# A change to a kernel

A Trainium2 kernel in raw Bass. Each change is traced through the code before it is run; then its result is given, and at the end why.

## The inputs

From the reference program:

~~~python
kernel_name = 'mk_audio_tower_d1_tok_audfeat256_r4_027551'
~~~

The reference program's inputs, by name, type and shape:

~~~text
x: float32 [128, 375, 64]
L0_tok_A_log: float32 [3, 64, 64]
L0_tok_D: float32 [3, 64]
L0_tok_W_dbc: float32 [3, 129, 64]
L0_tok_W_dt: float32 [3, 64, 1]
L0_tok_b_dt: float32 [3, 64]
L0_attn_Lambda_re: float32 [64]
L0_attn_Lambda_im: float32 [64]
L0_attn_B: float32 [64, 64, 2]
L0_attn_C: float32 [64, 64, 2]
L0_attn_D: float32 [64]
L0_attn_log_step: float32 [64, 1]
L0_ffn_router_w: float32 [32, 64]
L0_ffn_router_b: float32 [32]
L0_ffn_W1: float32 [32, 64, 16]
L0_ffn_b1: float32 [32, 16]
L0_ffn_W2: float32 [32, 16, 64]
L0_ffn_b2: float32 [32, 64]
~~~

## The kernel

This version passes the check below. Parts that the changes do not touch are left out, as marked.

~~~python
import concourse.bass as bass
from concourse import mybir
from contextlib import ExitStack
FP32 = mybir.dt.float32
BF16 = mybir.dt.bfloat16
ALU = mybir.AluOpType
ACT = mybir.ActivationFunctionType
D = 64
NS = 64
P = 128
LAYERS = 3
LENGTHS = (372, 186, 93)
W0 = 372
PAIR = 2 * W0
BANK = 512
PAIRS = D // 2
TILES_G = 4
# ... lines 18 to 27 stand in the diff
CG = 4
KB = 6
FILLS = KB // 2
COLS_Z = KB * CG * TB
EXPS_ON_JOINT_TABLE = 6
def known_below(n, limit):
    return isinstance(n, int) and n < limit
def ssm_stage(nc, io, hs, n_batch):
# ... lines 36 to 40 left out
    def G(at):
        l, g = at
        return gbase[l] + g
    ctx = ExitStack()
    with ctx:
        def sb(name, shape, dt=FP32):
            return ctx.enter_context(nc.sbuf_tensor(name, shape, dt))
        def ps(name, n):
            return ctx.enter_context(nc.psum_tensor(name, [P, n], FP32))
        def sem(name):
            return ctx.enter_context(nc.semaphore(name))
# ... lines 52 to 54 left out
        a_log = sb("a_log", [P, LAYERS, D])
        a_neg = sb("a_neg", [P, LAYERS, D])
        cols = sb("cols", [P, 2 * LAYERS])
        d_diag = sb("d_diag", [P, LAYERS, P])
# ... lines 59 to 79 stand in the diff
        dx_d = [nc.dram_tensor(f"dx_rows{i}", (P, W0), FP32, kind="Internal").ap() for i in range(2)]
        parts_d = nc.dram_tensor("delta_parts", (PARTS, P, W0), BF16, kind="Internal").ap()
        y_d = nc.dram_tensor("y_rows", (KB, TB, 2 * CG, D), FP32, kind="Internal").ap()
        s_const, s_cast, s_dout, s_zero = sem("constants_loaded"), sem("spread_cast"), sem("d_out_ready"), sem("zeros_set")
# ... lines 84 to 101 stand in the diff
            l, g = at
            return (io["x"] if l == 0 else hs[l - 1])[:, bass.ds(g * W0, W0)]
        def layer_bodies(eng, body):
            def group(l, g):
                n = groups[l]
                here = (l, g)
                if isinstance(g, int) and g < 2:
                    prev = (l, g - 1) if g else ((l - 1, groups[l - 1] - 1) if l else None)
                    before = (l - 1, groups[l - 1] - 2 + g) if l else None
                else:
                    prev, before = (l, g - 1), (l, g - 2)
# ... lines 113 to 117 left out
            for l in range(LAYERS):
# ... lines 119 to 121 left out
                with eng.Fori(1, n // 2 - 1) as k:
                    for half in range(2):
                        body(half, *group(l, 2 * k + half))
# ... lines 125 to 127 left out
        BEFORE_LAST = (LAYERS - 1, groups[-1] - 2)
        @block.sync
        def _(sp):
            for dst, src in ((wdt, io["wdt"]), (wB, io["wB"]), (wC, io["wC"]), (a_log, io["a_log"])):
                sp.dma_start(dst[:, :, :], src.rearrange("l p m -> p l m")).then_inc(s_const, 16)
            sp.dma_start(cols[:, :], io["cols"]).then_inc(s_const, 16)
# ... lines 134 to 139 stand in the diff
                l, g = at
                n = G(at)
                if not known_below(n, 2):
                    sp.wait_ge(s_read, 3 * (n - 1))
                if l:
                    sp.wait_ge(s_store, 16 * (gbase[l - 1] + 2 * g + 2))
                sp.dma_start(xT[buf][:, :], source(at)).then_inc(s_x, 16)
            def store_dx(at, buf):
                sp.wait_ge(s_dx, G(at) + 1)
                sp.dma_start(dx_d[buf], dx[:, :]).then_inc(s_dxd, 16)
            def store_parts(at):
                sp.wait_ge(s_lo, G(at) + 1)
                sp.dma_start(parts_d.rearrange("c p t -> p c t"), parts[:, :, :]).then_inc(s_pd, 16)
            def load_stack(at, buf):
                n = G(at)
                sp.wait_ge(s_pd, 16 * (n + 1))
                src = parts_d.rearrange("c (r q) t -> (c r) q t", q=TILES_G)
# ... lines 157 to 171 stand in the diff
                    sp.wait_ge(s_zev, FILLS * TILES_G * (n + 1))
                src = z_sb[buf][t:P:TB, :, t, :]
                dst = y_d.rearrange("k t j e -> t j k e")[t]
                sp.dma_start(dst, src).then_inc(s_diag, 16)
            def load_yT(at):
                n = G(at)
                sp.wait_ge(s_diag, 16 * TB * (n + 1))
                if not known_below(n, 1):
                    sp.wait_ge(s_Y, n)
                sp.dma_start(yT[:, :, :], y_d.rearrange("k t (g b) e -> (t g) k (b e)", b=2)).then_inc(s_yT, 16)
            def reload_x(at):
                n = G(at)
                if not known_below(n, 1):
                    sp.wait_ge(s_post, n)
                sp.dma_start(xP[:, :], source(at)).then_inc(s_xP, 16)
            def store_h(at):
                l, g = at
                n = W0 // 2 if pair_mean[l] else W0
                sp.wait_ge(s_post, G(at) + 1)
                sp.dma_start(hs[l][:, bass.ds(g * n, n)], y_out[:, 0:n]).then_inc(s_store, 16)
# ... lines 192 to 220 stand in the diff
                diagonal(LAST, 1, t)
            load_yT(LAST)
            store_h(LAST)
            sp.wait_ge(s_store, 16 * gbase[LAYERS])
        @block.tensor
# ... lines 226 to 233 stand in the diff
                T = LENGTHS[l]
                if p == 0:
                    pe.wait_ge(s_stk, 16 * (n + 1))
                if p >= SLOTS:
                    pe.wait_ge(s_scan, PAIRS * n + p - SLOTS + 1)
                elif not known_below(n, 1):
                    pe.wait_ge(s_scan, PAIRS * n - (2, 1, 3)[p] + 1)
                q, i = divmod(p, TPAIRS)
                slot = pair_slot(p).rearrange("p (e s t) -> p e s t", e=2, t=T)
                src = stk[buf][0:PARTS * QR, :, :].rearrange("p r (s t) -> p r s t", t=T)
                for e in range(2):
                    er = 2 * i + e
                    nc.tensor.matmul(slot[:, e, :, 1:], spread[0:PARTS * QR, TILES_G * q + er // TILES_G, :],
                                     src[:, er % TILES_G, :, 1:], start=True, stop=True).then_inc(s_arg, 1)
            def fill(at, buf, q, i):
# ... lines 249 to 256 left out
                for kk in range(2):
                    for g in range(CG):
                        t0 = TB * (CG * (2 * i + kk) + g)
                        h = hT[q % 2][:, t0:t0 + EPT * W0].rearrange("p (e t) -> p e t", t=W0)[:, :, 0:TB]
                        last = nc.tensor.matmul(zb[TB * 2 * g:TB * 2 * (g + 1), kk * EPT * TB:(kk + 1) * EPT * TB],
                                                Cst[buf][:, CG * (2 * i + kk) + g, :, :], h,
                                                start=True, stop=True, tile_position=(0, 2 * TB * g))
                last.then_inc(s_z, 1)
            def item(at, buf, i):
                l, _ = at
                n = G(at)
                if i == 0:
                    pe.wait_ge(s_x, 16 * (n + 1))
                    if not known_below(n, 3):
                        pe.wait_ge(s_post, n - 2)
                    elif n:
                        pe.wait_ge(s_read, 3 * n)
                elif i == 1:
                    pe.wait_ge(s_lo, n + 1)
                else:
# ... lines 277 to 282 stand in the diff
                if part == 0:
                    pe.wait_ge(s_yT, 16 * (n + 1))
                    pe.wait_ge(s_xP, 16 * (n + 1))
                    if after:
                        pe.wait_ge(s_read, 3 * (G(after) + 1))
                    if pair_mean[l]:
                        x = xP[:, :].rearrange("p (t two) -> p two t", two=2)
                        nc.tensor.matmul(prep[:, 0:W0 // 2], d_diag[:, l, :], x[:, 0, :], start=True, stop=False)
                        nc.tensor.matmul(prep[:, 0:W0 // 2], d_diag[:, l, :], x[:, 1, :], start=False, stop=False)
                    else:
                        nc.tensor.matmul(prep[:, 0:W0], d_diag[:, l, :], xP[:, :], start=True, stop=False)
                w = CG * TB // 2 if pair_mean[l] else CG * TB
                base = 0 if pair_mean[l] else CG * TB
                for k in (range(2) if part == 0 else range(2, KB)):
                    m = w if k < KB - 1 else (W0 - CG * TB * (KB - 1)) * w // (CG * TB)
                    last = nc.tensor.matmul(prep[:, k * w:k * w + m], yT[:, k, :], tmap[:, base:base + m],
                                            start=False, stop=(k == KB - 1))
                if part == 1:
                    last.then_inc(s_Y, 1)
            def body(half, here, prev, before, after):
                for p in range(PAIRS):
                    spread_delta(here, half, p)
                    q, i = divmod(p, TPAIRS)
                    if i in (2, 4, 6):
                        if q:
                            fill(here, half, q - 1, i // 2 - 1)
                        elif prev:
# ... lines 310 to 319 stand in the diff
            to_channels(LAST, None, 0)
            to_channels(LAST, None, 1)
        @block.scalar
        def _(act):
            nc.scalar.add_instruction(mybir.InstLoadActFuncSet(
                name=nc.get_next_instruction_name(), engine=mybir.EngineType.Activation, ins=[], outs=[],
                act_func_set_id=EXPS_ON_JOINT_TABLE))
            act.wait_ge(s_const, 16 * N_CONST)
            nc.scalar.activation(a_log[:, :, :], a_log[:, :, :], ACT.Exp).then_inc(s_aexp, 1)
            act.wait_ge(s_aexp, 1)
            nc.scalar.mul(a_neg[:, :, :], a_log[:, :, :], -1.0).then_inc(s_aneg, 1)
# ... lines 331 to 338 stand in the diff
                slot = pair_slot(p)
                act.wait_ge(s_arg, D * G(at) + 2 * p + 1)
                if isinstance(g, int) and g == 0 and p < SLOTS:
                    act.wait_ge(s_arg, D * G(at) + 2 * p + 2)
                    firsts = slot.rearrange("p (n t) -> p n t", t=T)[:, :, 0:1]
                    nc.scalar.copy(firsts, zero[:, 0:PAIR // T].unsqueeze(2))
                for e in range(2):
# ... lines 346 to 348 left out
                    bank = slot.rearrange("p (e s t) -> p e s t", e=2, t=T)[:, e, :, 1:]
                    last = nc.scalar.activation(bank, bank, ACT.Exp, scale=a_neg[:, l, c:c + 1])
                last.then_inc(s_dec, 1)
            def read_z(at, buf, q, i):
                n = G(at)
                act.wait_ge(s_z, FILLS * (TILES_G * n + q) + i + 1)
                if q == 0 and i == 0 and not known_below(n, 2):
                    act.wait_ge(s_diag, 16 * TB * (n - 1))
                src = zb[:, :].rearrange("p (k e t) -> p k t e", k=2, e=EPT)
                nc.scalar.copy(z_sb[buf][:, 2 * i:2 * i + 2, :, q * EPT:(q + 1) * EPT], src).then_inc(s_zev, 1)
            def take_dt(at):
# ... lines 360 to 374 stand in the diff
                if b == 0:
                    act.wait_ge(s_item, 3 * n + 3)
                    if not known_below(n, 2):
                        act.wait_ge(s_z, FILLS * TILES_G * (n - 1))
                ins = nc.scalar.activation(Cst[buf][:, :, b, :], prep[:, 0:COLS_Z].rearrange("p (k t) -> p k t", t=TB),
                                           ACT.Identity, scale=own[:, b:b + 1])
                if b == 1:
# ... lines 382 to 417 stand in the diff
                act.wait_ge(s_Y, n + 1)
                if not known_below(n, 1):
                    act.wait_ge(s_store, 16 * n)
                w = W0 // 2 if pair_mean[l] else W0
                nc.scalar.copy(y_out[:, 0:w], prep[:, 0:w]).then_inc(s_post, 1)
            def body(half, here, prev, before, after):
                for p in range(PAIRS):
                    decay(here, p)
                    q, i = divmod(p, TPAIRS)
                    if i in (2, 4, 6):
                        if q:
                            read_z(here, half, q - 1, i // 2 - 1)
                        elif prev:
                            read_z(prev, 1 - half, TILES_G - 1, i // 2 - 1)
                    if prev and p == 31:
                        post(prev)
                    if not after:
# ... lines 435 to 456 stand in the diff
                        take_C(after, 1 - half, p - 24)
            first = (0, 0)
            take_dt(first)
            absolute(first)
            decayed(first)
            one_plus(first)
# ... lines 463 to 471 stand in the diff
            layer_bodies(act, body)
            for i in range(FILLS):
                read_z(LAST, 1, TILES_G - 1, i)
# ... lines 475 to 482 stand in the diff
            dve.wait_ge(s_const, 16 * N_CONST)
            for i in range(2):
                src = hT[i][:, 0:EPT * P // 2].rearrange("p (r m) -> p r m", m=P)
                last = nc.vector.tensor_copy(spread[:, i * EPT // 2:(i + 1) * EPT // 2, :], src)
            last.then_inc(s_cast, 1)
            dve.wait_ge(s_cast, 1)
            def scan(at, p):
                n = G(at)
# ... lines 491 to 579 stand in the diff
W = 2 * UNIT
SEQS = W // T3
TOK = 124
NTOK = W // TOK
E_FFN, H_FFN = 32, 16
# ... lines 585 to 592 left out
def mixer_stage(nc, io, h_in, out_dram, n_batch):
    chunks = n_batch // 2 // SEQS
    ctx = ExitStack()
    with ctx:
        def sb(name, shape, dt=FP32):
            return ctx.enter_context(nc.sbuf_tensor(name, shape, dt))
        def ps(name):
            return ctx.enter_context(nc.psum_tensor(name, [P, 2 * BANK], FP32))
        def sem(name):
            return ctx.enter_context(nc.semaphore(name))
# ... lines 603 to 612 left out
        ident = const("ident", [P, P])
# ... lines 614 to 623 left out
        ones = sb("ones_row", [1, P])
        eps = sb("eps", [P, 1])
        c_re2, c_re2n, c_im2n = sb("c_re2", [P, P]), sb("c_re2n", [P, P]), sb("c_im2n", [P, P])
        col = sb("s5_cols", [P, 24])
        ang, red, kk, cs, sn, half = [sb(f"s5_{n}", [P, T3]) for n in ("ang", "red", "k", "cos", "sin", "half")]
# ... lines 629 to 631 left out
        xcA, sqA, stA, rsA, uA = [wide(n) for n in ("xcA", "sqA", "stA", "rsA", "uA")]
        xcB, sqB, stB, rsB, uB = [wide(n) for n in ("xcB", "sqB", "stB", "rsB", "uB")]
# ... lines 634 to 639 left out
        hotT = sb("hotT", [2 * E_FFN, W])
# ... lines 641 to 644 left out
        PA0, PA1, PB0, PB1 = ps("PA0"), ps("PA1"), ps("PB0"), ps("PB1")
        def banks(t, rows=P):
            return t[0:rows, :].rearrange("p (u c) -> p u c", u=2)[:, :, 0:UNIT]
        def flat(t):
            return t[:, :].rearrange("p (u c) -> p u c", u=2)
# ... lines 650 to 657 stand in the diff
        block = ctx.enter_context(nc.Block())
        @block.sync
        def _(sp):
            for t, src in loads:
                sp.dma_start(t[:, :], src).then_inc(s_load, 16)
            with sp.Fori(0, chunks) as c:
                sp.wait_ge(sB["fin"], c + 2)
                sp.dma_start(out_dram[:, bass.ds(c * W, W)], fin[:, :]).then_inc(sB["out"], 16)
            sp.wait_ge(sB["out"], 16 * chunks + 1)
        @block.tensor
        def _(pe):
# ... lines 669 to 672 left out
            def project(dst, wt, src, rows=P, start=True, stop=True):
                for n in range(2):
                    last = nc.tensor.matmul(banks(dst, rows)[:, n, :], wt, src[:, n, :], start=start, stop=stop)
                return last
            def mean(s, c, dst):
# ... lines 678 to 680 left out
            def var(s, c, dst, sq):
# ... lines 682 to 695 left out
            def a4(c):
                pe.wait_ge(sA["qpool"], 2 * c + 2)
                pe.wait_ge(sA["qdve"], 2 * c + 2)
                for n in range(2):
                    for i, wt in enumerate((c_re2, c_im2n, c_re2n, c_im2n)):
                        last = nc.tensor.matmul(banks(PA0)[:, n, :], wt[:, :], flat(qq[(0, 1, 3, 2)[i]])[:, n, :],
                                                start=(i == 0), stop=(i == 3))
                last.then_inc(sA["y"], 1)
            def b3(c):
                pe.wait_ge(sB["u"], c + 1)
                for j in range(NTOK):
                    dst = PB0[0:TOK, 2 * E_FFN * j:2 * E_FFN * (j + 1)]
                    nc.tensor.matmul(dst, ones[0:1, 0:TOK], rb[0:1, :], start=True, stop=False)
                    last = nc.tensor.matmul(dst, uB[:, TOK * j:TOK * (j + 1)], rw[:, :], start=False, stop=True)
                last.then_inc(sB["logits"], 1)
            def b4(c):
                pe.wait_ge(sB["pick"], 5 * c + 5)
                for j in range(NTOK):
                    n, m = divmod(j, NTOK // 2)
                    last = nc.tensor.transpose(PB1[:, BANK * n + TOK * m:BANK * n + TOK * (m + 1)],
# ... lines 716 to 747 left out
            b4(chunks - 1)
            b5(chunks - 1, False)
        @block.scalar
        def _(act):
            act.wait_ge(s_load, 16 * len(loads))
            nc.scalar.activation(col[:, 0:1], s5c[:, 2:3], ACT.Exp).then_inc(s_acol, 1)
            act.wait_ge(s_tab, 1)
            nc.scalar.activation(col[:, 3:4], col[:, 1:2], ACT.Exp).then_inc(s_acol, 1)
            nc.scalar.mul(c_re2[:, :], c_re[:, :], 2.0).then_inc(s_cn, 1)
            nc.scalar.mul(c_re2n[:, :], c_re[:, :], -2.0).then_inc(s_cn, 1)
            nc.scalar.mul(c_im2n[:, :], c_im[:, :], -2.0).then_inc(s_cn, 1)
            nc.scalar.copy(expand[:, :], expand_f[:, :]).then_inc(s_bf, 1)
            act.wait_ge(s_tab, 2)
# ... lines 761 to 772 stand in the diff
                nc.scalar.copy(flat(hotT), src).then_inc(sB["hotTcopy"], 1)
                nc.scalar.copy(flat(hotTb), src).then_inc(sB["hotTcopy"], 1)
            def b5(c):
                for k in range(TILES):
                    act.wait_ge(sB["hid"], TILES * c + k + 1)
                    if k >= 2:
# ... lines 779 to 794 stand in the diff
        def _(dve):
            dve.sem_inc(sB["fin"], 1)
            nc.vector.memset(ones[:, :], 1.0).then_inc(s_set, 1)
            nc.vector.memset(hot[:, NTOK * 2 * E_FFN:], 0.0)
            nc.vector.memset(eps[:, :], 1e-5).then_inc(s_set, 1)
            dve.wait_ge(s_load, 16 * len(loads))
            seen = [0]
            def then(ins):
                seen[0] += 1
                ins.then_inc(s_chain, 1)
                dve.wait_ge(s_chain, seen[0])
            tt, ts, stt = nc.vector.tensor_tensor, nc.vector.tensor_scalar, nc.vector.scalar_tensor_tensor
# ... lines 807 to 839 left out
            then(tt(cc(14), cc(12), cc(11), ALU.mult))
            then(tt(cc(15), cc(13), cc(11), ALU.mult))
            then(ts(tt0[:, :], sn[:, :], cc(15), None, ALU.mult))
            then(stt(t1r[:, :], cs[:, :], cc(14), tt0[:, :], ALU.mult, ALU.add))
            then(ts(tt1[:, :], sn[:, :], cc(14), None, ALU.mult))
            then(stt(t1i[:, :], cs[:, :], cc(15), tt1[:, :], ALU.mult, ALU.subtract))
            def seqs(t):
                return t[:, :].rearrange("p (s t) -> p s t", s=SEQS)
            for dst, src in ((T1R, t1r), (T1I, t1i), (COS, cs), (SIN, sn)):
                nc.vector.tensor_copy(seqs(dst), src[:, :].unsqueeze(1).broadcast_to([P, SEQS, T3]))
            then(nc.vector.memset(DEC[:, :], 0.0))
            then(ts(seqs(DEC)[:, :, 1:], seqs(COS)[:, :, 1:], 0.0, cc(3), ALU.mult, ALU.add))
            nc.vector.memset(top[:, 0:1], 0.0).then_inc(s_tables, 1)
# ... lines 853 to 861 stand in the diff
                dve.wait_ge(sA["bu"], c + 1)
                for i, (bank, table) in enumerate(((PA0, T1R), (PA1, T1I), (PA0, T1I), (PA1, T1R))):
                    tt(flat(pr[i]), banks(bank), flat(table), ALU.mult).then_inc(sA["prod"], 1)
            def a3b(c):
                dve.wait_ge(sA["w"], 2 * c + 1)
                nc.vector.tensor_tensor_scan(zr[:, :], DEC[:, :], wr[:, :], 0.0, ALU.mult, ALU.add).then_inc(sA["z"], 1)
                dve.wait_ge(sA["w"], 2 * c + 2)
                nc.vector.tensor_tensor_scan(zi[:, :], DEC[:, :], wi[:, :], 0.0, ALU.mult, ALU.add).then_inc(sA["z"], 1)
                dve.wait_ge(sA["z"], 2 * c + 2)
                tt(qq[2][:, :], zi[:, :], COS[:, :], ALU.mult).then_inc(sA["qdve"], 1)
                tt(qq[3][:, :], zi[:, :], SIN[:, :], ALU.mult).then_inc(sA["qdve"], 1)
            def a4(c):
                dve.wait_ge(sA["y"], c + 1)
                stt(flat(res), flat(uA), s5c[:, 3:4], banks(PA0), ALU.mult, ALU.add).then_inc(sA["t"], 1)
                dve.wait_ge(sA["t"], c + 1)
                tt(chunk(c), chunk(c), flat(res), ALU.add).then_inc(sA["h"], 1)
            def b3(c):
# ... lines 879 to 887 left out
                dve.wait_ge(sB["pick"], n + 1)
                tt(e3(eq), lg, over(top), ALU.is_equal).then_inc(sB["pick"], 1)
                dve.wait_ge(sB["pick"], n + 2)
                tt(score[0:TOK, :], eq[0:TOK, :], rev[0:TOK, :], ALU.mult).then_inc(sB["pick"], 1)
                dve.wait_ge(sB["pick"], n + 3)
                nc.vector.reduce_max(top2[0:TOK, :], e3(score), mybir.AxisListType.X).then_inc(sB["pick"], 1)
                dve.wait_ge(sB["pick"], n + 4)
                tt(e3(hot[:, 0:NTOK * 2 * E_FFN]), e3(score), over(top2), ALU.is_equal).then_inc(sB["pick"], 1)
            def b5(c):
                for k in range(TILES):
# ... lines 898 to 900 left out
                        dve.wait_ge(sB["down"], TILES * c + k - 1)
                    tt(flat(hid[k % 2]), banks(PB1), flat(relu[k % 2]), ALU.mult).then_inc(sB["masked"], 1)
                dve.wait_ge(sB["down"], TILES * c + TILES)
# ... lines 904 to 923 stand in the diff
        def _(pool):
            pool.sem_inc(sB["out"], 1)
            pool.wait_ge(s_tables, 1)
            def a3(c):
                tt = nc.gpsimd.tensor_tensor
                pool.wait_ge(sA["prod"], 4 * c + 2)
                tt(wr[:, :], pr[0][:, :], pr[1][:, :], ALU.subtract).then_inc(sA["w"], 1)
                pool.wait_ge(sA["prod"], 4 * c + 4)
                tt(wi[:, :], pr[2][:, :], pr[3][:, :], ALU.add).then_inc(sA["w"], 1)
                pool.wait_ge(sA["z"], 2 * c + 1)
                tt(qq[0][:, :], zr[:, :], COS[:, :], ALU.mult).then_inc(sA["qpool"], 1)
                tt(qq[1][:, :], zr[:, :], SIN[:, :], ALU.mult).then_inc(sA["qpool"], 1)
            with pool.Fori(0, chunks) as c:
                a3(c)
def _lay_out(x):
# ... lines 939 to 942 left out
    at = np.arange(P)
# ... lines 944 to 972 left out
    for t in range(TB):
        for g in range(CG):
            r, here = t * CG + g, TB * g + t
# ... lines 976 to 1007 left out
def kernel(**inputs):
# ... lines 1009 to 1014 left out
    io = {k[3:]: nc.dram_tensor(k, v.shape, FP32, kind="ExternalInput").ap() for k, v in arrays.items()}
# ... lines 1016 to 1019 left out
~~~

## The check

Each version is built for the chip and then run in the instruction-level simulator with its race detector on. The run must end, and the outputs must be finite and agree with the reference within bounds. A version can fail by a data race, a semaphore race, a deadlock, NaN or inf, wrong values, a read of memory that it has not written, or a refusal by the build. The simulator fills memory that was never written with NaN and refuses most reads of bytes that still belong to an earlier tile.

## Change 1, to the kernel above

~~~diff
--- before.py
+++ after.py
@@ -18,10 +18,11 @@
 TPAIRS = PAIRS // TILES_G
 EPT = D // TILES_G
 SLOTS = 3
-U_RING = 4
 CHUNK = 2
 CHUNKS = PAIRS // CHUNK
-BC_RING = 4
+HALVES = 2
+PRODS = CHUNKS // HALVES
+RING = 4
 PARTS = 3
 QR = P // TILES_G
 TB = 16
@@ -59,21 +60,22 @@
         spread = sb("spread", [P, EPT, P], BF16)
         own = sb("own_batch", [P, 2])
         tmap = sb("tmap", [CG * TB, 2 * CG * TB])
-        zero = sb("zero", [P, 8])
+        zero, minus = sb("zero", [P, 8]), sb("minus_one", [P, 1])
         xT = [sb(f"xT{i}", [P, W0]) for i in range(2)]
         xP = sb("xP", [P, W0])
         Bt = [sb(f"Bt{i}", [P, W0]) for i in range(2)]
         Cst = [sb(f"Cst{i}", [P, KB * CG, 2, TB]) for i in range(2)]
         parts = sb("parts", [P, PARTS, W0], BF16)
         stk = [sb(f"stk{i}", [P, TILES_G, W0], BF16) for i in range(2)]
-        dxb = [sb(f"dxb{i}", [P, CHUNK * PAIR]) for i in range(BC_RING)]
-        u = [sb(f"u{i}", [P, CHUNK * PAIR]) for i in range(U_RING)]
+        u = [sb(f"u{i}", [P, HALVES * CHUNK * PAIR]) for i in range(RING)]
         hT = [sb(f"hT{i}", [P, (EPT + 1) * W0]) for i in range(2)]
         z_sb = [sb(f"z_sb{i}", [P, KB, TB, D]) for i in range(2)]
         yT = sb("yT", [CG * TB, KB, P])
         y_out = sb("y_out", [P, W0])
         t_v, t_abs, t_w = [sb(n, [P, W0]) for n in ("t_v", "t_abs", "t_w")]
-        t_one, t_sum, delta, dx = [sb(n, [P, W0]) for n in ("t_one", "t_sum", "delta", "dx")]
+        t_one, t_ln, t_relu, dx = [sb(n, [P, W0]) for n in ("t_one", "t_ln", "t_relu", "dx")]
+        eye, neg_eye = sb("eye", [P, P]), sb("neg_eye", [P, P], BF16)
+        ones = sb("ones", [1, P + W0], BF16)
         db = [ps(f"decay{i}", 2 * BANK) for i in range(SLOTS)]
         zb = ps("z_bank", BANK)
         prep = ps("prep_bank", BANK)
@@ -84,18 +86,18 @@
         s_aexp, s_aneg = sem("a_exp"), sem("a_neg_ready")
         s_x, s_xP = sem("x_loaded"), sem("x_reloaded")
         s_item, s_read = sem("item_written"), sem("item_read")
-        s_abs, s_w, s_one, s_ln, s_relu = sem("abs_done"), sem("w_done"), sem("one_laid"), sem("ln_laid"), sem("relu_laid")
-        s_c, s_s, s_delta, s_dx = sem("rest_done"), sem("log1p_done"), sem("delta_done"), sem("dx_done")
-        s_hi, s_rest, s_mid, s_lo = sem("delta_hi"), sem("delta_rest"), sem("delta_mid"), sem("delta_lo")
-        s_hilaid, s_midlaid = sem("hi_laid"), sem("mid_laid")
+        s_abs, s_w, s_one, s_ln, s_relu = sem("abs_done"), sem("w_done"), sem("one_done"), sem("ln_done"), sem("relu_done")
+        s_delta, s_dx, s_neg = sem("delta_summed"), sem("dx_done"), sem("neg_eye_ready")
+        s_hi, s_rest, s_mid, s_rest2, s_lo = (sem("delta_hi"), sem("rest_summed"), sem("delta_mid"),
+                                              sem("rest_of_rest_summed"), sem("delta_lo"))
         s_dxd, s_pd, s_stk = sem("dx_stored"), sem("parts_stored"), sem("stack_loaded")
-        s_bc = [sem(f"broadcast{i}_loaded") for i in range(BC_RING)]
+        s_bc = [sem(f"broadcast{i}_loaded") for i in range(RING)]
         s_arg, s_dec, s_scan, s_u = sem("decay_args"), sem("decay_done"), sem("scan_done"), sem("u_done")
         s_z, s_zev = sem("z_written"), sem("z_read")
         s_diag, s_yT, s_Y, s_post, s_store = (sem("y_rows_stored"), sem("yT_loaded"), sem("Y_written"),
                                               sem("y_out_done"), sem("h_stored"))
         block = ctx.enter_context(nc.Block())
-        N_CONST = 10
+        N_CONST = 11
         def pair_slot(p):
             return db[p % SLOTS][:, BANK - W0:BANK + W0]
         def source(at):
@@ -134,6 +136,7 @@
             sp.dma_start(d_diag[:, :, :], io["d_diag"].rearrange("l p m -> p l m")).then_inc(s_const, 16)
             sp.dma_start(own[:, :], io["own"]).then_inc(s_const, 16)
             sp.dma_start(tmap[:, :], io["tmap"]).then_inc(s_const, 16)
+            sp.dma_start(eye[:, :], io["ident"]).then_inc(s_const, 16)
             for i in range(2):
                 sp.dma_start(hT[i][:, 0:EPT * P // 2], io["spread"][:, i * EPT * P // 2:(i + 1) * EPT * P // 2]).then_inc(s_const, 16)
             def load_x(at, buf):
@@ -157,15 +160,16 @@
                 sp.dma_start(stk[buf][0:PARTS * QR, :, :], src).then_inc(s_stk, 16)
             def broadcast(at, buf, c):
                 n = G(at)
-                slot, turn = c % BC_RING, CHUNKS // BC_RING * n + c // BC_RING
+                prod, half = divmod(c, HALVES)
                 if c == 0:
                     sp.wait_ge(s_dxd, 16 * (n + 1))
-                if not known_below(n, 1) or c >= BC_RING:
-                    sp.wait_ge(s_u, BC_RING * (turn - 1) + slot + 1)
+                if not known_below(n, 1) or prod >= RING:
+                    sp.wait_ge(s_scan, PAIRS * n + CHUNK * (c + 1 - HALVES * RING))
                 rows = dx_d[buf].rearrange("(b c e) t -> b c (e t)", b=2, e=2 * CHUNK)
                 for b in range(2):
                     src = rows[b, c:c + 1, :].broadcast_to([NS, CHUNK * PAIR])
-                    sp.dma_start(dxb[slot][b:P:2, :], src).then_inc(s_bc[slot], 16)
+                    dst = u[prod % RING][b:P:2, half * CHUNK * PAIR:(half + 1) * CHUNK * PAIR]
+                    sp.dma_start(dst, src).then_inc(s_bc[prod % RING], 16)
             def diagonal(at, buf, t):
                 n = G(at)
                 if t == 0:
@@ -192,29 +196,28 @@
             def body(half, here, prev, before, after):
                 for c in range(CHUNKS):
                     broadcast(here, half, c)
-                    if c == 0 and after:
+                    if c == 0:
+                        store_parts(here)
+                    if c == 1 and before:
+                        load_yT(before)
+                    if c == 3:
+                        load_stack(here, half)
+                    if c == 4 and after:
                         load_x(after, 1 - half)
-                    if c == 3 and before:
+                    if c == 7 and before:
                         store_h(before)
-                    if c == 4 and prev:
+                    if c == 8 and prev:
                         reload_x(prev)
-                    if 5 <= c < 13 and prev:
-                        for t in range(2 * (c - 5), 2 * (c - 4)):
+                    if c >= 10 and prev:
+                        for t in range(3 * (c - 10), min(3 * (c - 9), TB)):
                             diagonal(prev, 1 - half, t)
-                    if c == 13 and after:
+                    if c == 15 and after:
                         store_dx(after, 1 - half)
-                    if c == 13 and prev:
-                        load_yT(prev)
-                    if c == 14 and after:
-                        store_parts(after)
-                    if c == 15 and after:
-                        load_stack(after, 1 - half)
             first = (0, 0)
             load_x(first, 0)
             store_dx(first, 0)
-            store_parts(first)
-            load_stack(first, 0)
             layer_bodies(sp, body)
+            load_yT(BEFORE_LAST)
             store_h(BEFORE_LAST)
             reload_x(LAST)
             for t in range(TB):
@@ -226,8 +229,9 @@
         def _(pe):
             pe.wait_ge(s_const, 16 * N_CONST)
             pe.wait_ge(s_cast, 1)
-            pe.wait_ge(s_zero, 4)
+            pe.wait_ge(s_zero, 5)
             pe.wait_ge(s_dout, 1)
+            pe.wait_ge(s_neg, 2)
             def spread_delta(at, buf, p):
                 l, _ = at
                 n = G(at)
@@ -277,6 +281,32 @@
                     pe.wait_ge(s_read, 3 * n + 2)
                 nc.tensor.matmul(prep[:, 0:W0], (wdt, wB, wC)[i][:, l, :], xT[buf][:, :],
                                  start=True, stop=True).then_inc(s_item, 1)
+            def sum_delta(at, i):
+                n = G(at)
+                bank = prep[:, 0:W0]
+                if i == 0:
+                    pe.wait_ge(s_w, n + 1)
+                    pe.wait_ge(s_read, 3 * n + 1)
+                    nc.tensor.matmul(bank, eye[:, :], t_w[:, :], start=True, stop=False)
+                elif i == 1:
+                    pe.wait_ge(s_one, n + 1)
+                    nc.tensor.matmul(bank, eye[:, :], t_one[:, :], start=False, stop=False)
+                    nc.tensor.matmul(bank, ones[0:1, 0:P], ones[0:1, P:], start=False, stop=False)
+                elif i == 2:
+                    pe.wait_ge(s_ln, n + 1)
+                    nc.tensor.matmul(bank, eye[:, :], t_ln[:, :], start=False, stop=False)
+                else:
+                    pe.wait_ge(s_relu, n + 1)
+                    nc.tensor.matmul(bank, eye[:, :], t_relu[:, :], start=False, stop=True).then_inc(s_delta, 1)
+            def take_off(at, i):
+                n = G(at)
+                if i == 0:
+                    pe.wait_ge(s_hi, n + 1)
+                    pe.wait_ge(s_dx, n + 1)
+                else:
+                    pe.wait_ge(s_mid, n + 1)
+                nc.tensor.matmul(prep[:, 0:W0], neg_eye[:, :], parts[:, i, :],
+                                 start=False, stop=True).then_inc((s_rest, s_rest2)[i], 1)
             def to_channels(at, after, part):
                 l, _ = at
                 n = G(at)
@@ -310,10 +340,20 @@
                             fill(prev, 1 - half, TILES_G - 1, i // 2 - 1)
                     if after and p in (1, 19, 23):
                         item(after, 1 - half, (1, 19, 23).index(p))
+                    if after and p in (5, 7, 8, 9):
+                        sum_delta(after, (5, 7, 8, 9).index(p))
+                    if after and p in (13, 16):
+                        take_off(after, (13, 16).index(p))
                     if prev and p in (27, 29):
                         to_channels(prev, after, (27, 29).index(p))
-            for i in range(3):
-                item((0, 0), 0, i)
+            first = (0, 0)
+            item(first, 0, 0)
+            for i in range(4):
+                sum_delta(first, i)
+            take_off(first, 0)
+            take_off(first, 1)
+            item(first, 0, 1)
+            item(first, 0, 2)
             layer_bodies(pe, body)
             for i in range(FILLS):
                 fill(LAST, 1, TILES_G - 1, i)
@@ -331,8 +371,9 @@
             for l in range(LAYERS):
                 last = nc.scalar.mul(d_diag[:, l, :], d_diag[:, l, :], 0.5 if pair_mean[l] else 1.0)
             last.then_inc(s_dout, 1)
+            nc.scalar.mul(neg_eye[:, :], eye[:, :], -1.0).then_inc(s_neg, 1)
             act.wait_ge(s_aneg, 1)
-            act.wait_ge(s_zero, 4)
+            act.wait_ge(s_zero, 5)
             def decay(at, p):
                 l, g = at
                 T = LENGTHS[l]
@@ -360,15 +401,13 @@
                 l, _ = at
                 n = G(at)
                 act.wait_ge(s_item, 3 * n + 1)
-                if not known_below(n, 1):
-                    act.wait_ge(s_one, n)
                 sc, bi = cols[:, 2 * l:2 * l + 1], cols[:, 2 * l + 1:2 * l + 2]
                 nc.scalar.activation(t_v[:, :], prep[:, 0:W0], ACT.Identity, scale=sc, bias=bi).then_inc(s_read, 1)
             def take_B(at, buf):
                 n = G(at)
                 act.wait_ge(s_item, 3 * n + 2)
                 if not known_below(n, 2):
-                    act.wait_ge(s_u, CHUNKS * (n - 1))
+                    act.wait_ge(s_u, PRODS * (n - 1))
                 nc.scalar.copy(Bt[buf][:, :], prep[:, 0:W0]).then_inc(s_read, 1)
             def take_C(at, buf, b):
                 n = G(at)
@@ -382,36 +421,33 @@
                     ins.then_inc(s_read, 1)
             def absolute(at):
                 act.wait_ge(s_read, 3 * G(at) + 1)
-                if not known_below(G(at), 1):
-                    act.wait_ge(s_c, G(at))
                 nc.scalar.activation(t_abs[:, :], t_v[:, :], ACT.Abs).then_inc(s_abs, 1)
             def decayed(at):
                 act.wait_ge(s_abs, G(at) + 1)
+                if not known_below(G(at), 1):
+                    act.wait_ge(s_delta, G(at))
                 nc.scalar.activation(t_w[:, :], t_abs[:, :], ACT.Exp, scale=-1.0).then_inc(s_w, 1)
             def one_plus(at):
                 act.wait_ge(s_w, G(at) + 1)
-                nc.scalar.activation(prep[:, 0:W0], t_w[:, :], ACT.Identity, bias=1.0).then_inc(s_one, 1)
+                nc.scalar.activation(t_one[:, :], t_w[:, :], ACT.Identity, scale=-1.0, bias=minus[:, 0:1]).then_inc(s_one, 1)
             def logarithm(at):
-                act.wait_ge(s_c, G(at) + 1)
-                nc.scalar.activation(prep[:, 0:W0], t_w[:, :], ACT.Ln, bias=1.0).then_inc(s_ln, 1)
+                act.wait_ge(s_w, G(at) + 1)
+                nc.scalar.activation(t_ln[:, :], t_w[:, :], ACT.Ln, bias=1.0).then_inc(s_ln, 1)
             def positive(at):
-                act.wait_ge(s_s, G(at) + 1)
-                nc.scalar.activation(prep[:, 0:W0], t_v[:, :], ACT.Relu).then_inc(s_relu, 1)
+                act.wait_ge(s_read, 3 * G(at) + 1)
+                nc.scalar.activation(t_relu[:, :], t_v[:, :], ACT.Relu).then_inc(s_relu, 1)
             def high(at):
                 n = G(at)
                 act.wait_ge(s_delta, n + 1)
                 if not known_below(n, 1):
                     act.wait_ge(s_pd, 16 * n)
-                nc.scalar.copy(parts[:, 0, :], delta[:, :]).then_inc(s_hi, 1)
-            def lay_high(at):
-                act.wait_ge(s_hi, G(at) + 1)
-                nc.scalar.copy(prep[:, 0:W0], parts[:, 0, :]).then_inc(s_hilaid, 1)
+                nc.scalar.copy(parts[:, 0, :], prep[:, 0:W0]).then_inc(s_hi, 1)
             def middle(at):
                 act.wait_ge(s_rest, G(at) + 1)
-                nc.scalar.copy(parts[:, 1, :], t_sum[:, :]).then_inc(s_mid, 1)
-            def lay_middle(at):
-                act.wait_ge(s_mid, G(at) + 1)
-                nc.scalar.copy(prep[:, 0:W0], parts[:, 1, :]).then_inc(s_midlaid, 1)
+                nc.scalar.copy(parts[:, 1, :], prep[:, 0:W0]).then_inc(s_mid, 1)
+            def low(at):
+                act.wait_ge(s_rest2, G(at) + 1)
+                nc.scalar.copy(parts[:, 2, :], prep[:, 0:W0]).then_inc(s_lo, 1)
             def post(at):
                 l, _ = at
                 n = G(at)
@@ -435,22 +471,20 @@
                         continue
                     if p == 1:
                         take_dt(after)
+                        absolute(after)
                     if p == 3:
-                        absolute(after)
+                        decayed(after)
                     if p == 5:
-                        decayed(after)
+                        one_plus(after)
+                        logarithm(after)
                     if p == 7:
-                        one_plus(after)
-                    if p == 9:
-                        logarithm(after)
+                        positive(after)
                     if p == 11:
-                        positive(after)
-                    if p == 13:
                         high(after)
-                        lay_high(after)
-                    if p == 16:
+                    if p == 15:
                         middle(after)
-                        lay_middle(after)
+                    if p == 17:
+                        low(after)
                     if p == 21:
                         take_B(after, 1 - half)
                     if p in (24, 25):
@@ -463,9 +497,8 @@
             logarithm(first)
             positive(first)
             high(first)
-            lay_high(first)
             middle(first)
-            lay_middle(first)
+            low(first)
             take_B(first, 0)
             take_C(first, 0, 0)
             take_C(first, 0, 1)
@@ -475,8 +508,10 @@
             post(LAST)
         @block.vector
         def _(dve):
-            tt, stt = nc.vector.tensor_tensor, nc.vector.scalar_tensor_tensor
+            tt = nc.vector.tensor_tensor
             nc.vector.memset(zero[:, :], 0.0).then_inc(s_zero, 1)
+            nc.vector.memset(minus[:, :], -1.0).then_inc(s_zero, 1)
+            nc.vector.memset(ones[:, :], 1.0).then_inc(s_neg, 1)
             nc.vector.memset(prep[:, :], 0.0).then_inc(s_zero, 1)
             for h in hT:
                 nc.vector.memset(h[:, EPT * W0:EPT * W0 + TB], 0.0).then_inc(s_zero, 1)
@@ -491,89 +526,41 @@
                 q, i = divmod(p, TPAIRS)
                 if i == 0 and (not known_below(n, 1) or q >= 2):
                     dve.wait_ge(s_z, FILLS * (TILES_G * n + q - 1))
-                c, part = divmod(p, CHUNK)
+                c, part = divmod(p, HALVES * CHUNK)
                 if part == 0:
-                    dve.wait_ge(s_u, CHUNKS * n + c + 1)
+                    dve.wait_ge(s_u, PRODS * n + c + 1)
                 dve.wait_ge(s_dec, PAIRS * n + p + 1)
                 nc.vector.tensor_tensor_scan(hT[q % 2][:, i * PAIR:(i + 1) * PAIR], pair_slot(p),
-                                             u[c % U_RING][:, part * PAIR:(part + 1) * PAIR], 0.0,
+                                             u[c % RING][:, part * PAIR:(part + 1) * PAIR], 0.0,
                                              ALU.mult, ALU.add).then_inc(s_scan, 1)
-            def rest_of_one(at):
-                dve.wait_ge(s_one, G(at) + 1)
-                stt(t_one[:, :], prep[:, 0:W0], 1.0, t_w[:, :], ALU.subtract, ALU.subtract).then_inc(s_c, 1)
-            def log1p(at):
-                n = G(at)
-                dve.wait_ge(s_c, n + 1)
-                dve.wait_ge(s_ln, n + 1)
+            def times_x(at, buf):
+                n = G(at)
+                dve.wait_ge(s_delta, n + 1)
+                dve.wait_ge(s_x, 16 * (n + 1))
                 if not known_below(n, 1):
-                    dve.wait_ge(s_mid, n)
-                tt(t_sum[:, :], prep[:, 0:W0], t_one[:, :], ALU.subtract).then_inc(s_s, 1)
-            def add_relu(at):
-                n = G(at)
-                dve.wait_ge(s_s, n + 1)
-                dve.wait_ge(s_relu, n + 1)
-                if not known_below(n, 1):
-                    dve.wait_ge(s_dx, n)
-                tt(delta[:, :], prep[:, 0:W0], t_sum[:, :], ALU.add).then_inc(s_delta, 1)
-            def rest(at):
-                dve.wait_ge(s_delta, G(at) + 1)
-                dve.wait_ge(s_hilaid, G(at) + 1)
-                tt(t_sum[:, :], delta[:, :], prep[:, 0:W0], ALU.subtract).then_inc(s_rest, 1)
-            def low(at):
-                dve.wait_ge(s_rest, G(at) + 1)
-                dve.wait_ge(s_midlaid, G(at) + 1)
-                tt(parts[:, 2, :], t_sum[:, :], prep[:, 0:W0], ALU.subtract).then_inc(s_lo, 1)
+                    dve.wait_ge(s_dxd, 16 * n)
+                tt(dx[:, :], prep[:, 0:W0], xT[buf][:, :], ALU.mult).then_inc(s_dx, 1)
             def body(half, here, prev, before, after):
                 for p in range(PAIRS):
                     scan(here, p)
-                    if not after:
-                        continue
-                    if p == 6:
-                        rest_of_one(after)
-                    if p == 8:
-                        log1p(after)
-                    if p == 10:
-                        add_relu(after)
-                    if p == 13:
-                        rest(after)
-                    if p == 16:
-                        low(after)
-            first = (0, 0)
-            rest_of_one(first)
-            log1p(first)
-            add_relu(first)
-            rest(first)
-            low(first)
+                    if after and p == 9:
+                        times_x(after, 1 - half)
+            times_x((0, 0), 0)
             layer_bodies(dve, body)
         @block.gpsimd
         def _(pool):
             tt = nc.gpsimd.tensor_tensor
             def inject(at, buf, c):
                 n = G(at)
-                slot = c % BC_RING
-                pool.wait_ge(s_bc[slot], 32 * (CHUNKS // BC_RING * n + c // BC_RING + 1))
+                slot = c % RING
+                pool.wait_ge(s_bc[slot], 32 * HALVES * (PRODS // RING * n + c // RING + 1))
                 if c == 0:
                     pool.wait_ge(s_read, 3 * n + 2)
-                if not known_below(n, 1) or c >= U_RING:
-                    pool.wait_ge(s_scan, PAIRS * n + CHUNK * (c - U_RING + 1))
-                channels = "p (e t) -> p e t"
-                tt(u[c % U_RING][:, :].rearrange(channels, t=W0), dxb[slot][:, :].rearrange(channels, t=W0),
-                   Bt[buf][:, :].unsqueeze(1).broadcast_to([P, 2 * CHUNK, W0]), ALU.mult).then_inc(s_u, 1)
-            def times_x(at, buf):
-                n = G(at)
-                pool.wait_ge(s_delta, n + 1)
-                pool.wait_ge(s_x, 16 * (n + 1))
-                if not known_below(n, 1):
-                    pool.wait_ge(s_dxd, 16 * n)
-                tt(dx[:, :], delta[:, :], xT[buf][:, :], ALU.mult).then_inc(s_dx, 1)
+                here = u[slot][:, :].rearrange("p (e t) -> p e t", t=W0)
+                tt(here, here, Bt[buf][:, :].unsqueeze(1).broadcast_to([P, 2 * HALVES * CHUNK, W0]), ALU.mult).then_inc(s_u, 1)
             def body(half, here, prev, before, after):
-                for c in range(CHUNKS):
+                for c in range(PRODS):
                     inject(here, half, c)
-                    if not after:
-                        continue
-                    if c == 10:
-                        times_x(after, 1 - half)
-            times_x((0, 0), 0)
             layer_bodies(pool, body)
 T3 = LENGTHS[2]
 UNIT = W0
@@ -650,8 +637,8 @@
         def chunk(c):
             return h3[:, bass.ds(c * W, W)].rearrange("p (u c) -> p u c", u=2)
         s_load, s_set, s_tab, s_acol, s_abig = sem("c_loaded"), sem("consts_set"), sem("tables_step"), sem("cols_exp"), sem("sins")
-        sA = {n: sem("A_" + n) for n in ("mean", "xc", "sq", "var", "std", "rstd", "u", "bu", "prod", "w", "z", "qpool", "qdve", "y", "t", "h")}
-        sB = {n: sem("B_" + n) for n in ("mean", "xc", "sq", "var", "std", "rstd", "u", "logits", "pick", "hotT", "hotTcopy",
+        sA = {n: sem("A_" + n) for n in ("mean", "xc", "sq", "var", "log", "rstd", "u", "bu", "prod", "w", "z", "qpool", "qdve", "y", "t", "h")}
+        sB = {n: sem("B_" + n) for n in ("mean", "xc", "sq", "var", "log", "rstd", "u", "logits", "pick", "hotT", "hotTcopy",
                                          "hid", "mask", "relu", "masked", "down", "fin", "out")}
         s_cn, s_chain, s_tables = sem("c_scaled"), sem("dve_chain"), sem("tables_done")
         s_bf = sem("expand_cast")
@@ -761,12 +748,17 @@
             nc.scalar.activation(sn[:, :], red[:, :], ACT.Sin).then_inc(s_abig, 1)
             nc.scalar.activation(half[:, :], red[:, :], ACT.Sin, scale=0.5).then_inc(s_abig, 1)
             act.wait_ge(s_set, 2)
+            nc.scalar.add_instruction(mybir.InstLoadActFuncSet(
+                name=nc.get_next_instruction_name(), engine=mybir.EngineType.Activation, ins=[], outs=[],
+                act_func_set_id=EXPS_ON_JOINT_TABLE))
             def square(s, c, xc, sq):
                 act.wait_ge(s["xc"], c + 1)
                 nc.scalar.activation(sq[:, :], xc[:, :], ACT.Square).then_inc(s["sq"], 1)
-            def std(s, c, src, dst):
+            def inverse_std(s, c, src, log, dst):
                 act.wait_ge(s["var"], c + 1)
-                nc.scalar.activation(flat(dst), banks(src), ACT.Sqrt, bias=eps[:, 0:1]).then_inc(s["std"], 1)
+                nc.scalar.activation(flat(log), banks(src), ACT.Ln, bias=eps[:, 0:1]).then_inc(s["log"], 1)
+                act.wait_ge(s["log"], c + 1)
+                nc.scalar.activation(dst[:, :], log[:, :], ACT.Exp, scale=-0.5).then_inc(s["rstd"], 1)
             def b4(c):
                 act.wait_ge(sB["hotT"], c + 1)
                 src = banks(PB1, 2 * E_FFN)
@@ -779,16 +771,16 @@
                         act.wait_ge(sB["masked"], TILES * c + k - 1)
                     nc.scalar.activation(flat(relu[k % 2]), banks(PB0), ACT.Relu, bias=b1[:, k:k + 1]).then_inc(sB["relu"], 1)
             square(sA, 0, xcA, sqA)
-            std(sA, 0, PA0, stA)
+            inverse_std(sA, 0, PA0, stA, rsA)
             with act.Fori(1, chunks) as i:
                 square(sA, i, xcA, sqA)
                 square(sB, i - 1, xcB, sqB)
-                std(sA, i, PA0, stA)
-                std(sB, i - 1, PB0, stB)
+                inverse_std(sA, i, PA0, stA, rsA)
+                inverse_std(sB, i - 1, PB0, stB, rsB)
                 b4(i - 1)
                 b5(i - 1)
             square(sB, chunks - 1, xcB, sqB)
-            std(sB, chunks - 1, PB0, stB)
+            inverse_std(sB, chunks - 1, PB0, stB, rsB)
             b4(chunks - 1)
             b5(chunks - 1)
         @block.vector
@@ -853,9 +845,7 @@
             def center(s, c, src, xc):
                 dve.wait_ge(s["mean"], c + 1)
                 tt(flat(xc), chunk(c), banks(src), ALU.subtract).then_inc(s["xc"], 1)
-            def scale(s, c, st, rs, xc, out):
-                dve.wait_ge(s["std"], c + 1)
-                nc.vector.reciprocal(rs[:, :], st[:, :]).then_inc(s["rstd"], 1)
+            def scale(s, c, rs, xc, out):
                 dve.wait_ge(s["rstd"], c + 1)
                 tt(out[:, :], xc[:, :], rs[:, :], ALU.mult).then_inc(s["u"], 1)
             def a3(c):
@@ -904,20 +894,20 @@
                 dve.wait_ge(sB["out"], 16 * c + 1)
                 stt(flat(fin), banks(PA1), 0.0, chunk(c), ALU.max, ALU.add).then_inc(sB["fin"], 1)
             center(sA, 0, PA0, xcA)
-            scale(sA, 0, stA, rsA, xcA, uA)
+            scale(sA, 0, rsA, xcA, uA)
             a3(0), a3b(0), a4(0)
             with dve.Fori(1, chunks) as i:
                 center(sA, i, PA0, xcA)
                 center(sB, i - 1, PB0, xcB)
-                scale(sA, i, stA, rsA, xcA, uA)
-                scale(sB, i - 1, stB, rsB, xcB, uB)
+                scale(sA, i, rsA, xcA, uA)
+                scale(sB, i - 1, rsB, xcB, uB)
                 a3(i)
                 b3(i - 1)
                 a3b(i)
                 a4(i)
                 b5(i - 1)
             center(sB, chunks - 1, PB0, xcB)
-            scale(sB, chunks - 1, stB, rsB, xcB, uB)
+            scale(sB, chunks - 1, rsB, xcB, uB)
             b3(chunks - 1)
             b5(chunks - 1)
         @block.gpsimd
~~~

### Trace

1. Hunks in order.
- Constants: `U_RING` and `BC_RING` become `RING = 4`; `HALVES = 2`, `PRODS = 8`.
- SBUF: `dxb`, `delta`, `t_sum` go; `u` doubles; `minus`, `t_ln`, `t_relu`, `eye`, `neg_eye`, `ones` arrive.
- Semaphores: laid/rest ones go; `s_neg`, `s_rest2` arrive; `N_CONST` 11.
- sync: `eye` load, broadcasts straight into `u`, a new schedule for parts, stack, x and yT.
- tensor: `sum_delta` and `take_off` accumulate in `prep`.
- scalar: softplus terms go to SBUF, the three parts are copied from `prep`.
- vector: `times_x` moves here. gpsimd: in-place product over eight channels.
- mixer: Sqrt and reciprocal become Ln and Exp; `"std"` becomes `"log"`; a table load is added.

2. Counts and space. Constant loads: 4 + cols + d_diag + own + tmap + eye + 2 = 11, matching. `s_zero`: zero, minus, prep and two hT make 5. `s_neg`: ones and neg_eye make 2, and PE waits for the full 2, so both are in. `dxb` frees 4 x 5952 B and `u` adds the same; `delta`/`t_sum` swap for `t_ln`/`t_relu`. Growth is about 1.8 KB: small. `eye` rests on `io["ident"]`; the mixer has `const("ident", [P, P])`, while the lines filling `arrays` are left out.

3. Does the `u` ring get overwritten early? Prod k uses `u[k % 4]`, c = 2k and 2k+1. At n=0, c=8 waits `s_scan` >= 2*(9-8)=2: scans 0,1 read exactly the first half of prod 0. c=9 waits 4. At c=0 of group n the wait is 32n-14, that is scans through p=17 of group n-1, the last users of slot 0's first half (prod 4). At c=15 it is 32n+16, scans 14 and 15 included. Each scan follows `s_u`, so gpsimd has finished too. This closes on `PAIRS * n + CHUNK * (c + 1 - HALVES * RING)`.

4. `s_bc[slot]` gets 2 DMAs x 16 per c, 64 per prod, two prods per group. inject waits 64*(2n + c//4 + 1): 64 for c=0, 128 for c=4, 192 for the next group. Can a later DMA fill the count early? The next DMA into a slot waits for a scan, which waited for the product, which had waited for the full count. No. Shapes: 2976/372 = 8 channels against a broadcast of 8. Scan p takes prod p//4, part p%4: p=31 reads prod 7, part 3.

5. `prep` bank for after = n. take_dt reads after `s_item` 3n+1; sum_delta(0), start=True, waits `s_read` 3n+1. Terms 1, 2, 3 wait `s_one`, `s_ln`, `s_relu`; only the last increments `s_delta`, and matmuls complete in program order. take_off(0) waits `s_hi` and `s_dx`, so both readers have finished. middle waits `s_rest`, take_off(1) waits `s_mid`, low waits `s_rest2`, item 1 waits `s_lo`. No other PE write goes to `prep` from p=5 to p=16 (to_channels at 27, 29; items at 1, 19, 23).

6. Does start=False after stop=True still add? The Trainium skill's PSUM page says `last_mm` has no observable effect and that a matmul without `first_mm` adds where the bit is set. sum_delta(0) set all columns 0..371, so delta - hi and delta - hi - mid result. bf16 negated identity against bf16 parts gives exact products.

7. Read against read: high (ACT) and `times_x` (DVE) both read `prep` after `s_delta`; in the prologue nothing else orders them. The bytes are not altered by either, and the next write waits for both. The PSUM page says two engines reading one bank and quadrant at once collide on silicon. Whether the simulator's detector counts two reads is not shown. This stays open as a risk.

8. Values. softplus = relu(v) + ln(1+w) + (w - (fl(1+w) - 1)). w + t_one sits near -1, so tiny w is rounded by at most about 6e-8, harmless. `minus` holds -1.0 and ACT has waited `s_zero` 5. `ones[0:1, 0:P]` by `ones[0:1, P:]` is a K=1 product giving 1 in [128, 372].

9. Scratch reuse. decayed waits `s_delta` n: PE has read `t_w`, `t_one`, `t_ln`, `t_relu` of n-1, and that sum needed all ACT readers complete. The dropped `s_c` wait guarded `t_abs`, whose only reader (decayed) was waited by one_plus via `s_w`. `t_v`: positive of n-1 completed before high passed `s_delta`. `parts`: high waits `s_pd` 16n, PE's reads of `parts` 0 and 1 precede `s_rest` and `s_rest2`. `dx`: `s_dxd` 16n. `xT[buf]`: load_x of n waits `s_read` 3(n-1), which covers item 1 of n-2, behind `s_lo`, behind take_off(0), behind `s_dx`.

10. DRAM. store_parts(n) at c=0 follows the wait 32n-14 on scans, so spread_delta of n-1 has passed `s_stk`: `parts_d` was read. `y_d`: diagonal(m-1) at c=10 of body m is issued after load_yT(m-2) at c=1. Is that read complete? Broadcast c=10 waits `s_scan` 32m+6, and those scans follow PE's to_channels(m-2) in body m-1, which waited `s_yT`. Closed. Before diagonal(LAST), store_h(BEFORE_LAST) waits `s_post`.

11. Deadlock by the late load_yT? PE at p=27 of body m needs yT(m-1), issued at c=1 of body m+1. sync gets there with scans 32m+20, `s_lo` from ACT p=17, and diagonals whose `s_zev` comes at p=6: all before p=27. At the last body `load_yT(BEFORE_LAST)` stands after the loop. Diagonals: c=10..14 give 15, c=15 gives t=15; 16 in all.

12. Inside a body: `s_w` (ACT p=3) before PE 5; `s_one`, `s_ln` (5) before 7, 8; `s_relu` (7) before 9; `s_hi` (11) and `s_dx` (DVE 9) before 13; `s_mid` (15) before 16; `s_lo` (17) before 19. PE p=0 needs the stack at c=3, whose broadcast waits only 32m-8. Item 0 at p=1 needs load_x at c=4, wait 32m-6. load_x still precedes store_h in the body, as c=0 preceded c=3, so the layer dependence asks for the same earlier stores. Prologue order on PE matches ACT's.

13. Mixer. exp(-0.5 ln(var + eps)) is the inverse deviation; Exp waits `s["log"]`. The ScalarE page gives a joint exp and ln set. `stA` is rewritten after var(c+1), which follows center(c+1), behind DVE's wait for rstd(c). `rsA` is rewritten by ACT: scale(c) precedes center(c+1) on the in-order DVE, and `xc` leads through square and var to that write. After the Ln read, `PA0` and `PB0` are reused only behind `u`. Any hidden PE use of `"std"` cannot be seen.

14. Weighing: rings, bank handoffs and schedule close. The riskiest new access is DVE's read of `prep` beside ACT's; its overwrite closes on `pe.wait_ge(s_dx, n + 1)`, and only a read-read bank rule would fail it. Smaller risks are rounding into the router's choice and unseen lines. The forecast is a pass.

Verdict before the run: it passes the check (chance of passing: 77 in 100).

### Result

The version failed with a data race.

~~~text
PsumBankConflict: PSUM bank conflict (core 0): DVE READ(prep_bank) and the earlier Activation READ(prep_bank) both use PSUM bank 7, partitions 0-31, and nothing orders them: the earlier instruction is Activation instruction #13 and engine DVE is only synchronized with Activation instructions through #12.
Prior Instruction I-7047 : ACT TensorCopy wait:S[delta_summed]>=1 out=[dt.bfloat16@parts_set:[[1116, 128], [1, 372]]] in=[dt.float32@prep_bank_set:[[512, 128], [1, 372]]]  update:S[delta_hi]++1
Current Instruction I-11540 : DVE TensorTensor wait:S[x_loaded]>=16 out=[dt.float32@dx_set:[[372, 128], [1, 372]]] in=[dt.float32@prep_bank_set:[[512, 128], [1, 372]], dt.float32@xT0_set:[[372, 128], [1, 372]]] op=AluOpType.mult  update:S[dx_done]++1
~~~

## Trying a fix

Step 7 of the trace found this fault and left it open. Activation instruction #13 is `high`, updating `delta_hi`; DVE is synchronized only through #12 when `times_x`, updating `dx_done`, reads PSUM bank 7. The repair is to put one read after the other.

~~~diff
--- before.py
+++ after.py
@@ -537,4 +537,5 @@
                 n = G(at)
                 dve.wait_ge(s_delta, n + 1)
+                dve.wait_ge(s_hi, n + 1)
                 dve.wait_ge(s_x, 16 * (n + 1))
                 if not known_below(n, 1):
~~~

`s_hi` rises when `high` completes, so the DVE read follows it; `take_off` already waits for both. The new risk is a cycle: DVE stops after scan 9 until ACT passes p=11. Decay 11 needs `spread_delta` 11, which needs only scans through 8, and `high` needs `s_relu` from p=7 and the sum at PE p=9, so none forms. No tile or semaphore is added. What remains is a second fault hidden behind this early one, or wrong values. Chance of passing: 84 in 100.

The patched version stopped with an error in the simulator.

~~~text
RuntimeError: I-1953: start=False matmul into prep_bank outside an open accumulation group in that PSUM bank (none started, already stopped, or the data belongs to another group): missing start=True?
~~~

### A second try, on top of the first

The first try's cause held: the bank conflict is gone, and a fault that it hid shows. I-1953 is a start=False matmul into `prep_bank` with no open group. In the prologue, `sum_delta(first, 3)` ends the five-matmul sum with stop=True, which lets `high` and `times_x` read it. `take_off(first, 0)` then issues `start=False, stop=True` into that closed group, and `take_off(first, 1)` repeats this; the change added both. A repair that keeps these matmuls under the simulator's group rule must give each a group of its own that still holds delta. Clearing stop would leave `high`, `times_x` and `middle` reading open groups, so each `take_off` instead sums the terms again from start=True, in the same order, then subtracts the high part and, the second time, the middle part. `low` waits for `s_rest2` before ACT rewrites any term.

~~~diff
--- before.py
+++ after.py
@@ -306,6 +306,13 @@
                 else:
                     pe.wait_ge(s_mid, n + 1)
-                nc.tensor.matmul(prep[:, 0:W0], neg_eye[:, :], parts[:, i, :],
-                                 start=False, stop=True).then_inc((s_rest, s_rest2)[i], 1)
+                bank = prep[:, 0:W0]
+                nc.tensor.matmul(bank, eye[:, :], t_w[:, :], start=True, stop=False)
+                nc.tensor.matmul(bank, eye[:, :], t_one[:, :], start=False, stop=False)
+                nc.tensor.matmul(bank, ones[0:1, 0:P], ones[0:1, P:], start=False, stop=False)
+                nc.tensor.matmul(bank, eye[:, :], t_ln[:, :], start=False, stop=False)
+                nc.tensor.matmul(bank, eye[:, :], t_relu[:, :], start=False, stop=False)
+                for j in range(i + 1):
+                    last = nc.tensor.matmul(bank, neg_eye[:, :], parts[:, j, :], start=False, stop=(j == i))
+                last.then_inc((s_rest, s_rest2)[i], 1)
             def to_channels(at, after, part):
                 l, _ = at
~~~

Every start=False matmul into `prep` now follows a start=True in its own group, and every read follows a stop. Both restarts wait for all readers: `s_hi` and `s_dx`, then `s_mid`. The same order of sums gives the same delta, so the parts keep their values. Semaphore counts and space stay. The cost is eleven more matmuls per group of columns. The remaining risks are a later race not yet reached, wrong values and the mixer's left-out lines. Chance of passing: 82 in 100.

The patched version passed the check.

The run confirms both waits and groups: the ordered reads pass, and so do the restarted sums. The patched version was not run on a chip. The `s_hi` wait cures the conflict: `times_x` now always reads after `high`. Regrouping satisfies the simulator's group rule, but gives up subtracting from the sum left in `prep`, for eleven more matmuls. By the PSUM page the chip would subtract from that sum rightly without it, so this half of the patch answers the check alone. No run tested it without the `s_hi` wait. The second try's "must" is too strong for the chip: the PSUM page allows a synchronised read of a partial sum on hardware.

## Why change 1 failed

Two engines on one PSUM bank and quadrant must be ordered, reads against reads included; the rule is the PSUM page's, and the check applies it. Before the change `high` and `times_x` shared `delta` in SBUF, which is no PSUM bank.

The second rule is the simulator's: for this kernel's matmuls, one with start=False needs an open group in its bank, and stop=True closes the group. By the PSUM page `last_mm` has no observable effect on hardware, so this rule alone shows no wrong sum on silicon. Before the change the printed matmuls into `prep` kept to it.

On a chip. It would be harmed whenever the two reads overlap: the PSUM page measured `PSUM_COLLISION` and mostly wrong read data for this pairing. This kernel on a chip: not run.

The trace in hindsight. Step 7 found the exact pair, then left it open: "Whether the simulator's detector counts two reads is not shown". The PSUM page it cites includes reads against reads in the rule. Step 14 then set aside a certain missing order as "only a read-read bank rule".

Step 7 also limited the gap to the prologue. In the body, `times_x` follows scan 9, while `high` follows decay 11. PE's spread for p=11 waits only for `s_scan` >= 32n + 9, which covers scans 0 to 8. Nothing orders the pair there either (not run).

Step 5 checked only the later write, through `s_hi` and `s_dx`, never the two readers against each other. Step 6 asked whether start=False after stop=True still adds and answered for the chip; the first try's run showed that the simulator refuses such a matmul. Step 8's rounding stayed within the check's bounds in the patched version. The recounted waits in steps 3, 4, 10, 11 and 12 hold.

To carry over. When a change moves a shared operand from SBUF into a PSUM bank, check that every two engines touching the same quadrant of that bank are ordered, two readers included. One semaphore that releases both readers orders neither against the other. Check too that each start=False matmul falls in a group still open, since the simulator refused the one after stop=True here.
